# A change to a kernel

A Trainium2 kernel in raw Bass. Each change is traced through the code before it is run; then its result is given, and at the end why.

## The inputs

From the reference program:

~~~python
kernel_name = 'mk_seq_preln_d1_jaxref_r4_43890f'
_drawn_inputs = setup_inputs
def setup_inputs(seed: int=0):
    np.random.seed(seed)
    _w = jnp.asarray
    def _L0_attn_setup():
        import jax, jax.numpy as jnp
        import numpy as np
        HEADS = 32
        key = jax.random.key(seed)
        ks = jax.random.split(key, 5)
        H = 1024
        B, S = (2, 512)
        w_scale = 1.0 / np.sqrt(H)
        return {'x': jax.random.normal(ks[0], (B, S, H), dtype=jnp.float32), 'attn_qkvw': jax.random.normal(ks[1], (H, 3 * H), dtype=jnp.float32) * w_scale, 'attn_qkvb': jax.random.normal(ks[2], (3 * H,), dtype=jnp.float32) * 0.02, 'attn_ow': jax.random.normal(ks[3], (H, H), dtype=jnp.float32) * w_scale, 'attn_ob': jax.random.normal(ks[4], (H,), dtype=jnp.float32) * 0.02}
    _L0_attn_in = _L0_attn_setup()
    def _L0_ffn_setup():
        import jax, jax.numpy as jnp
        import numpy as np
        D = 1024
        F = 2752
        B, S = (4, 512)
        key = jax.random.key(seed)
        k_x, k_g, k_u, k_d = jax.random.split(key, 4)
        scale = 0.02
        return {'x': jax.random.normal(k_x, (B, S, D), dtype=jnp.float32), 'W_gate': jax.random.normal(k_g, (F, D), dtype=jnp.float32) * scale, 'W_up': jax.random.normal(k_u, (F, D), dtype=jnp.float32) * scale, 'W_down': jax.random.normal(k_d, (D, F), dtype=jnp.float32) * scale}
    _L0_ffn_in = _L0_ffn_setup()
    _d = {'L0_attn_x': _L0_attn_in['x'], 'L0_attn_attn_qkvw': _L0_attn_in['attn_qkvw'], 'L0_attn_attn_qkvb': _L0_attn_in['attn_qkvb'], 'L0_attn_attn_ow': _L0_attn_in['attn_ow'], 'L0_attn_attn_ob': _L0_attn_in['attn_ob'], 'L0_ffn_W_gate': _L0_ffn_in['W_gate'], 'L0_ffn_W_up': _L0_ffn_in['W_up'], 'L0_ffn_W_down': _L0_ffn_in['W_down']}
    _x0 = _d['L0_attn_x']
    _d['L0_attn_x'] = jax.random.normal(jax.random.fold_in(jax.random.key(seed), 1), (2, 1024, 1024), dtype=_x0.dtype)
    del _x0
    return _d
def setup_inputs(seed=0):
    import zlib
    import numpy as np
    out = dict(_drawn_inputs(seed))
    spreads = {}
    factors = {'L0_attn_attn_qkvb': 2.756, 'L0_attn_attn_ob': 2.815}
    for name, (base, spread) in spreads.items():
        noise = np.random.default_rng([zlib.crc32(name.encode()), seed]).standard_normal(out[name].shape)
        drawn = base * np.exp(spread * noise) if base else spread * noise
        out[name] = jnp.asarray(drawn.astype(out[name].dtype))
    for name, factor in factors.items():
        out[name] = (out[name] * factor).astype(out[name].dtype)
    return out
~~~

## The kernel

This version passes the check below. Parts that the changes do not touch are left out, as marked.

~~~python
import concourse.bass as bass
from concourse import mybir
from contextlib import ExitStack
B, S, H, HEADS, HD, F = 2, 1024, 1024, 32, 32, 2752
P = 128
KT = H // P
TT = S // P
NF = (F + P - 1) // P
FL = F - (NF - 1) * P
GH = 8
NG = HEADS // GH
ALL = B * HEADS
VW = 66
NPU = 5
LAG = 3
LEAD = 48
PACE = 3
AHEAD = 11
EPS = 1e-5
SCALE = HD ** -0.5
POOL_PL = (1, 4, 7, 10, 13)
NGU = 2 * NF - 1
NW = 3 * NG
PAIRS = NF // 2
ROWS = [slice(0, P)] * (NF - 1) + [slice(P - FL, P)]
def schedule():
    steps, made, later = [], set(), []
    def step(*s):
        steps.append(s)
        made.add(s)
    def defer(units, *s):
        later.append([units, s])
    follow = {}
    def due():
        for d in later:
            d[0] -= 1
        for d in [d for d in later if d[0] <= 0]:
            later.remove(d)
            step(*d[1])
            for units, s in follow.get(d[1][0], lambda *a: ())(*d[1][1:]):
                defer(units, *s)
    def until(*s):
        while s not in made:
            due()
    follow["whi"] = lambda i, n: [(2, ("wlo", i, n))]
    follow["vh"] = lambda g, t: [(1, ("vl", g, t))]
    follow["qh"] = lambda c, what, half: [(1, ("ql", c, what, half))]
    follow["ohi"] = lambda i, n: [(2, ("olo", i, n))]
    follow["cin"] = lambda c, half: [(5, ("cdiv", c, half))]
    follow["cdiv"] = lambda c, half: [(4, ("ch", c, half))]
    follow["ch"] = lambda c, half: [(2, ("cl", c, half))]
    follow["cl"] = lambda c, half: [(2, ("cst", c, half))]
    follow["trh"] = lambda n, t, g: [(1, ("trl", n, t, g))]
    follow["nload"] = lambda n, t: [(8, ("nnorm", n, t))]
    follow["osum"] = lambda n, half: [(1, ("ostat", n)), (1, ("ystore", n))] if half else []
    def transposed(n, t):
        for g in range(2):
            step("tr", n, t, g)
            step("trh", n, t, g)
            step("trl", n, t, g)
    def pair(t0):
        step("norm", t0)
        for t in (t0, t0 + 1):
            if t + 4 < TT:
                step("xload", t + 4)
    loads = [0]
    def loaded(i):
        while loads[0] <= min(i, B * NW - 1):
            n = loads[0]
            if n:
                until("wlo", n - 1, 3)
            step("wload", n)
            for q in range(4):
                defer(5 + q, "whi", n, q)
            loads[0] += 1
    groups = []
    def bank():
        while len(groups) >= 2 and groups[-2] not in made:
            yield None
    def past(g):
        while g >= 2 and ("ctx", GH * (g - 1) - 1, TT - 1, 1) not in made:
            yield None
    def v_group(g):
        loaded(3 * g + 1)
        until("wlo", 3 * g, 3)
        yield from past(g)
        for t in range(TT):
            yield from v_tile(g, t)
        loaded(3 * g + 2)
    def v_tile(g, t):
        yield from bank()
        for k in range(KT):
            step("v", g, t, k)
            if k == KT - 1:
                groups.append(("vl", g, t))
                defer(2, "vh", g, t)
            yield 1.5
    def qk_chunk(c, what):
        i = 3 * (c // 2) + 1 + what
        loaded(i)
        until("wlo", i, 3)
        if c == B * KT - 1 and what == 1:
            step("oload", 0)
        for half in range(2):
            if c == KT - 1 and what == 1 and half == 1:
                until("wlo", NW, 3)
                defer(1, "nload", 1, 0)
                defer(1, "nload", 1, 1)
            yield from bank()
            for k in range(KT):
                step("qk", c, what, half, k)
                if k == KT - 1:
                    groups.append(("ql", c, what, half))
                    defer(2, "qh", c, what, half)
                yield 3
        if c % 2 and not (c == KT - 1 and what == 1):
            loaded(i + 2)
    def turned(t):
        while ("nnorm", 1, t) not in made:
            yield None
        for g in range(2):
            yield from bank()
            step("tr", 1, t, g)
            groups.append(("trl", 1, t, g))
            defer(1, "trh", 1, t, g)
            yield 2
    def second_batch():
        defer(1, "nload", 1, 2)
        defer(1, "nload", 1, 3)
        yield from turned(0)
        yield from turned(1)
        loaded(NW + 1)
        yield from past(NG)
        for t in range(TT):
            yield from v_tile(NG, t)
            if t + 2 < TT:
                yield from turned(t + 2)
                if t + 4 < TT:
                    defer(2, "nload", 1, t + 4)
        loaded(NW + 2)
        yield from qk_chunk(KT, 0)
        yield from qk_chunk(KT, 1)
    def split_o(i):
        for n in range(4):
            defer(1 + n if i == 0 else 4 + n, "ohi", i, n)
    def project(b):
        if b == 0:
            split_o(0)
            while ("ql", B * KT - 1, 1, 1) not in made:
                yield None
            step("boload")
            for n in range(2):
                step("ctload", n)
                step("xrload", n)
                defer(5, "xbo", n)
            for i in range(1, 4):
                while ("olo", i - 1, 3) not in made:
                    yield None
                step("oload", i)
                split_o(i)
                while i == 1 and ("olo", 1, 3) not in made:
                    yield None
        for t in range(TT):
            n = TT * b + t
            for half in range(2):
                while ("olo", 2 * half + 1, 3) not in made:
                    yield None
                yield from bank()
                for k in range(KT):
                    step("o", n, half, k)
                    if k == KT - 1:
                        groups.append(("osum", n, half))
                        defer(2, "osum", n, half)
                    yield 3
                if half == 0 and n + 2 < B * TT:
                    while n + 2 == TT and ("cst", B * KT - 1, 1) not in made:
                        yield None
                    if n:
                        until("ystore", n - 1)
                    step("ctload", n + 2)
                    step("xrload", n + 2)
                    defer(6, "xbo", n + 2)
            if b == 1:
                if t == 0:
                    until("ostat", TT - 1)
                    step("rstd", 2)
                    for m in range(3):
                        defer(1, "nload", 2, m)
                else:
                    until("nnorm", 2, t - 1)
                    transposed(2, t - 1)
                    if t + 2 < TT:
                        defer(1, "nload", 2, t + 2)
                if t in (4, 5):
                    step("gload", t - 4)
    def background():
        for b in range(B):
            if b:
                yield from second_batch()
            for c in range(1, KT):
                if c % 2 == 0:
                    yield from v_group(NG * b + c // 2)
                yield from qk_chunk(KT * b + c, 0)
                yield from qk_chunk(KT * b + c, 1)
        yield from project(0)
    def run(steps_of):
        for _ in steps_of:
            due()
    def load_stack(j):
        if j < ALL:
            while ("qk", j // 4, 1, 1, KT - 1) not in made:
                more()
            for what in range(2):
                for half in range(2):
                    until("ql", j // 4, what, half)
            step("stack", j)
    def scores(j, t, half):
        step("a", j, t, half)
        if t == TT - 1 and half == 1:
            step("mm", j)
            defer(2, "mrow", j)
# ... lines 222 to 239 left out
    run(qk_chunk(0, 1))
    for what in range(2):
        for half in range(2):
            until("ql", 0, what, half)
    step("ones")
    marks = [(0, 96), (190, 960), (238, 1184), (262, 1280), (462, 2144), (512, 2400)]
    def target(s):
        for (s0, w0), (s1, w1) in zip(marks, marks[1:]):
            if s <= s1:
                return w0 + (w1 - w0) * (s - s0) / (s1 - s0)
        return 1e9
    bg, spent = background(), 0
    def more():
        nonlocal spent
        w = next(bg)
        if w is None:
            due()
        else:
            spent += w
        return w
    def fill(s):
        nonlocal spent
        most = spent + 6
        while spent < min(target(s) + 4, most):
            w = next(bg, None)
            if w is None:
                break
            spent += w
# ... lines 268 to 277 left out
    rest, pend, sums, parts = [], [], [], []
    def context(j, t, half):
        if t == 0 and half == 0:
            while ("v", j // GH, TT - 1, KT - 1) not in made:
                more()
            until("vl", j // GH, TT - 1)
        step("ctx", j, t, half)
        if t == TT - 1:
            step("u", j, half)
            if half == 1 and j % 4 == 3:
                sums.append(j // 4)
    def inverse(c):
        step("zin", c)
        defer(6, "zinv", c)
    last = 2 * ALL * TT
    for u in range(last):
        j, t, half = u // 16, u // 2 % TT, u % 2
# ... lines 295 to 301 left out
        if sums and u % 4 == 2:
            c = sums.pop(0)
            inverse(c)
            parts += [(u + 10, c, 0), (u + 30, c, 1)]
        if parts and u >= parts[0][0]:
            _, c, h = parts.pop(0)
            until("zinv", c)
            step("cin", c, h)
            defer(5, "cdiv", c, h)
        if t == 0:
            until("mrow", j)
        step("p", j, t, half)
        rest.append((j, t, half))
        if len(rest) > 1:
# ... lines 316 to 330 left out
    c = sums.pop(0)
    inverse(c)
    for h in range(2):
        defer(12 + h, "cin", c, h)
    run(bg)
    run(project(1))
    while later:
        due()
    transposed(2, TT - 1)
    step("rstd", 3)
    for t in range(TT):
        step("yin", 0, t)
    def gate_up(b, f):
        whats = (0, 1) if f < NF - 1 else (0,)
        order = [(what, half) for half in range(2) for what in whats] if f == 0 else [(what, half) for what in whats for half in range(2)]
        for what, half in order:
            step("g", b, f, what, half)
    def load_gu(i):
        if i < B * NGU:
            step("gload", i)
    def down(b, n, t):
        for half in range(2):
            step("y", b, n, t, half)
        if n == PAIRS - 1:
            step("out", b, t)
    for b in range(B):
        base = NGU * b
        for f in range(NF):
            gate_up(b, f)
            if f == 0:
                load_gu(base + 2)
                if b == 0:
                    step("dload", 0, 0)
                    step("dload", 0, 1)
            if f == NF - 2:
                step("dload", b, NF - 2)
                step("dload", b, NF - 1)
            if f < NF - 1:
                load_gu(base + 2 * f + 3)
                if f < NF - 2:
                    load_gu(base + 2 * f + 4)
            if b == 0 and f in (NF - 4, NF - 3):
                for t in range(2):
                    step(("nload", "nnorm")[f == NF - 3], 3, t)
            if f % 2 == 0 and 2 <= f < NF - 2:
# ... lines 376 to 395 left out
                step("dload", 1, 0)
                step("dload", 1, 1)
        if b == 0:
            load_gu(NGU + 1)
            for t in range(TT):
                step("yin", 1, t)
    return steps
def of_v(g, t):
    return g * TT + t + 1
def of_qk(c, what, half):
    return (c * 2 + what) * 2 + half + 1
def of_tile(j, t, half):
    return (j * TT + t) * 2 + half + 1
def of_split(i):
    return 4 * (i + 1)
def of_part(c, half):
    return 2 * c + half + 1
def of_tr(n, t, g):
    return (n * TT + t) * 2 + g + 1
def of_norm(n, t):
    return n * TT + t + 1
def of_rstd(n, t0=0):
    return t0 // 2 + 1 if n == 0 else TT // 2 + n
def of_o(n, half):
    return 2 * n + half + 1
def of_product(b, f, what, half):
    return b * 2 * NGU + (half * 2 + what if f == 0 else 4 * f + 2 * what + half) + 1
def of_unit(i):
    b, n = divmod(i, NGU)
    return max(of_product(b, n // 2, n % 2, half) for half in range(2))
def of_fh(b, f, half):
    return (b * NF + f) * 2 + half + 1
def of_y(b, n, t, half):
    return ((b * PAIRS + n) * TT + t) * 2 + half + 1
def on_pool(n):
    return n % 16 in POOL_PL
def pool_lows(n):
    return n // 16 * len(POOL_PL) + sum(m < n % 16 for m in POOL_PL)
class Line:
    def __init__(self, engine, sems):
        self.engine, self.sems, self.passed = engine, sems, {}
    def wait_ge(self, name, n):
        if n > self.passed.get(name, 0):
            self.passed[name] = n
            self.engine.wait_ge(self.sems[name], n)
SEMS = ["d_const", "d_w", "g_wh", "v_wl", "p_tr", "a_xh", "v_xl", "v_st", "v_var", "a_sd", "v_rq", "v_n", "d_s", "v_ss",
        "p_v", "a_vh", "v_vl", "p_qk", "a_qh", "v_ql", "d_stg0", "d_stg1", "d_st0", "d_st1", "d_st2",
        "p_a", "v_mx", "v_mm", "p_m", "v_mh", "v_ml", "d_m0", "d_m1", "p_st", "a_p", "a_ph", "g_pl", "v_pl", "p_pv",
        "a_u", "d_u0", "d_u1", "d_z0", "d_z1", "v_r", "d_r0", "d_r1", "d_c0", "d_c1", "g_cs", "a_ch", "v_cl", "d_cs",
        "d_o", "g_oh", "v_ol", "d_bo", "d_ct0", "d_ct1", "d_ct2", "d_xr0", "d_xr1", "d_xr2", "g_xr", "p_o", "v_o", "v_os",
        "d_ys0", "d_ys1", "d_ys2", "d_yi", "d_g0", "d_g1", "a_gh", "v_gl", "d_d", "g_dh", "g_dl",
        "p_g", "a_sg", "v_h", "a_hh", "a_top", "v_hl", "p_y", "v_y", "d_out", "v_one"] + [f"d_x{t}" for t in range(4)] + [f"d_n{t}" for t in range(TT)]
def program(nc, x, wqkv, bqkv, wo, bo, wg, wu, wd, ident, out):
    f32, f32r = mybir.dt.float32, mybir.dt.float32r
    ALU, ACT, AX = mybir.AluOpType, mybir.ActivationFunctionType, mybir.AxisListType
    ctx = ExitStack()
    with ctx:
        s = {name: ctx.enter_context(nc.semaphore(name)) for name in SEMS}
        ps = [ctx.enter_context(nc.psum_tensor(f"ps{i}", [P, 512], f32)) for i in range(8)]
        def sb(name, shape, dt=f32):
            return ctx.enter_context(nc.sbuf_tensor(name, shape, dt))
        base = -(-nc.sbuf_base // 32) * 32
        xh = sb("xh", [P, KT, S], f32r)
        xl = sb("xl", [P, KT, S], f32r)
# ... lines 460 to 469 left out
        def at(name, kb, shape, dt=f32, start=None):
            return nc.alloc_sbuf_tensor_at(name, shape, dt, offset=(zone if start is None else start) + int(1024 * kb))
# ... lines 472 to 474 left out
        stg = [at(f"stg{i}", 40 + 4 * i, [P, 2, 512], f32r) for i in range(2)]
# ... lines 476 to 480 left out
        uu = [at(f"uu{i}", 92 + 4 * i, [65, S]) for i in range(2)]
# ... lines 482 to 484 left out
        ca, cb, cr = ([at(f"{n}{i}", (135, 72)[i] + k, [P, 512]) for i in range(2)] for n, k in (("ca", 0), ("cb", 2), ("cr", 4)))
        ch, cl = ([at(f"{n}{i}", (135, 72)[i] + k, [P, 512], f32r) for i in range(2)] for n, k in (("ch", 2), ("cl", 4)))
# ... lines 487 to 491 left out
                3: [at(f"turn3_{t}", (136, 44)[t % 2], [P, H]) for t in range(TT)]}
        ct = [at(f"ct{i}", 8 * i, [P, 2, KT, P], f32r) for i in range(3)]
        xr = [at(f"xr{i}", (24, 28, 44)[i], [P, H]) for i in range(3)]
        oraw = at("oraw", 32, [P, KT, 256])
        bo_b = at("bo_b", 40, [P, H])
        y = at("y", 0, [P, TT, H])
        graw = [at(f"graw{i}", 32 + 4 * i, [P, KT, P]) for i in range(2)]
# ... lines 499 to 510 left out
        def internal(name, shape):
            return nc.dram_tensor(name, shape, f32, kind="Internal").ap()
        q_d = internal("q_d", (ALL, 96, S))
        k_d = internal("k_d", (ALL, 96, S))
        c_d = internal("c_d", (2, B * H, S))
        z_d = internal("z_d", (ALL, S))
        r_d = internal("r_d", (ALL, S))
# ... lines 518 to 520 left out
        def halves(half):
            return slice(512 * half, 512 * half + 512)
        def tile_of(t):
            return slice(P * t, P * t + P)
        def down_slot(b, f):
            return f % 3 if f < NF - 1 else 3 + b
# ... lines 527 to 530 left out
            def product3(dst, ah, al, bh, bl, k, last):
                e.matmul(dst, ah, bh, start=(k == 0), stop=False)
                e.matmul(dst, al, bh, start=False, stop=False)
                return e.matmul(dst, ah, bl, start=False, stop=last)
# ... lines 535 to 680 left out
        def act_program(e):
            act = Line(e, s)
            for what, *at_ in plan:
# ... lines 684 to 691 left out
                elif what == "trh":
# ... lines 693 to 699 left out
                    if n == 2:
                        act.wait_ge("p_pv", of_tile(ALL - 1, TT - 1, 1))
                        act.wait_ge("p_st", of_tile(ALL - 1, TT - 1, 1))
                        for i in range(2):
                            act.wait_ge(f"d_u{i}", 48 * ALL // 2)
                            act.wait_ge(f"d_m{i}", 32 * ALL // 2)
                        act.wait_ge("d_cs", 32 * of_part(B * KT - 1, 1))
                    elif n == 3:
# ... lines 708 to 720 left out
                elif what == "qh":
# ... lines 722 to 724 left out
                    act.wait_ge("p_qk", n)
                    act.wait_ge("d_const", 32)
                    act.wait_ge("p_tr", of_tr(c // KT, TT - 1, 1))
                    act.wait_ge(f"d_stg{sl}", 192 * ((n - 1) // 2))
                    bias = bqkv_c[:, KT * kind + c % KT:KT * kind + c % KT + 1]
                    e.activation(stg[sl][:, 0, :], ps[6 + bank_of["qk", c, kind, half]][:, :], ACT.Identity, bias=bias).then_inc(s["a_qh"], 1)
                elif what == "ones":
# ... lines 732 to 740 left out
                elif what == "u":
                    j, half = at_
                    act.wait_ge("p_pv", of_tile(j, TT - 1, half))
                    act.wait_ge(f"d_u{j % 2}", 48 * (j // 2))
                    e.activation(uu[j % 2][:, halves(half)], ps[4 + half][0:65, :], ACT.Copy).then_inc(s["a_u"], 1)
                elif what == "ch":
                    c, half = at_
# ... lines 748 to 783 left out
        def dve_program(e):
# ... lines 785 to 801 left out
            for what, *at_ in plan:
# ... lines 803 to 860 left out
                    e.tensor_tensor(wl[:, sl, z], wraw[:, z, :], wh[:, sl, z], ALU.subtract).then_inc(s["v_wl"], 1)
# ... lines 862 to 915 left out
                elif what == "olo":
                    i, n = at_
                    k, z = slice(2 * n, 2 * n + 2), slice(256 * i, 256 * i + 256)
                    dve.wait_ge("g_oh", i * 4 + n + 1)
                    e.tensor_tensor(xl[:, k, z], oraw[:, k, :], xh[:, k, z], ALU.subtract).then_inc(s["v_ol"], 1)
                elif what == "osum":
                    n, half = at_
                    z = halves(half)
# ... lines 924 to 952 left out
        def pool_program(e):
            pool = Line(e, s)
            for what, *at_ in plan:
# ... lines 956 to 973 left out
                elif what == "cdiv":
                    c, half = at_
                    n = of_part(c, half)
                    i = int(n == 2 * B * KT)
                    pool.wait_ge(f"d_c{i}", 96 if i else 96 * n)
                    e.tensor_tensor(ca[i][:, :], ca[i][:, :], cb[i][:, :], ALU.add).then_inc(s["g_cs"], 1)
                    pool.wait_ge("g_cs", 2 * n - 1)
                    e.tensor_tensor(ca[i][:, :], ca[i][:, :], cr[i][:, :], ALU.mult).then_inc(s["g_cs"], 1)
                elif what == "ohi":
                    i, n = at_
                    k, z = slice(2 * n, 2 * n + 2), slice(256 * i, 256 * i + 256)
                    pool.wait_ge("d_o", 16 * (i + 1))
                    pool.wait_ge("p_qk", of_qk(B * KT - 1, 1, 1))
                    pool.wait_ge("p_v", of_v(B * NG - 1, TT - 1))
                    e.tensor_scalar(xh[:, k, z], oraw[:, k, :], 1.0, 0.0, ALU.mult, ALU.add).then_inc(s["g_oh"], 1)
                elif what == "xbo":
                    n, = at_
                    pool.wait_ge(f"d_xr{n % 3}", 16 * (n // 3 + 1))
                    pool.wait_ge("d_bo", 16)
                    e.tensor_tensor(xr[n % 3][:, :], xr[n % 3][:, :], bo_b[:, :], ALU.add).then_inc(s["g_xr"], 1)
# ... lines 994 to 1008 left out
        def sp_program(e):
            sp = Line(e, s)
            def copy(dst, src, name):
                dst, src = (a.bitcast(f32) if a.dtype == f32r else a for a in (dst, src))
                e.dma_start(dst, src).then_inc(s[name], 16)
            copy(idt[:, :], ident, "d_const")
            copy(bqkv_c[:, :], bqkv, "d_const")
            for what, *at_ in plan:
# ... lines 1017 to 1024 left out
                elif what == "nload":
                    n, t = at_
                    if n == 1:
                        if t < 2:
                            sp.wait_ge("v_wl", of_split(NW))
                        elif t < 4:
                            sp.wait_ge(f"d_stg{t % 2}", 192 * (of_qk(KT - 1, 1, 1) // 2))
                        else:
                            sp.wait_ge("p_tr", of_tr(1, t - 2, 1))
                        src = x[1, tile_of(t), :]
# ... lines 1035 to 1053 left out
                        sp.wait_ge("p_tr", of_tr(1, 1, 1))
                    g, kind = divmod(i % NW, 3)
                    copy(wraw[:, :, :], wqkv[(2, 0, 1)[kind], g], "d_w")
                elif what == "ql":
                    c, kind, half = at_
                    n = of_qk(c, kind, half)
                    sl = (n - 1) % 2
                    sp.wait_ge("v_ql", n)
                    dst, three = (q_d, (0, 0, 1)) if kind == 0 else (k_d, (0, 1, 0))
                    for r, part in enumerate(three):
                        for h in range(4):
                            copy(dst[4 * c + h, HD * r:HD * r + HD, halves(half)], stg[sl][HD * h:HD * h + HD, part, :], f"d_stg{sl}")
                elif what == "stack":
                    j, = at_
                    m = of_qk(j // 4, 1, 1)
                    sp.wait_ge("d_stg0", 192 * (m // 2))
                    sp.wait_ge("d_stg1", 192 * (m // 2))
                    sp.wait_ge("p_st", of_tile(j - 3, TT - 1, 1) if j >= 3 else 0)
                    copy(qst[j % 3][0:96, :], q_d[j], f"d_st{j % 3}")
                    copy(kst[j % 3][0:96, :], k_d[j], f"d_st{j % 3}")
                elif what == "mrow":
                    j, = at_
                    sp.wait_ge("v_ml", j + 1)
                    copy(qst[j % 3][96:97, :], mh[:, j % 2, :], f"d_m{j % 2}")
                    copy(qst[j % 3][97:98, :], ml[:, j % 2, :], f"d_m{j % 2}")
                elif what == "u":
                    j, half = at_
                    if half == 1:
                        sp.wait_ge("a_u", 2 * (j + 1))
                        copy(c_d[0, HD * j:HD * j + HD, :], uu[j % 2][0:HD, :], f"d_u{j % 2}")
                        copy(c_d[1, HD * j:HD * j + HD, :], uu[j % 2][HD:2 * HD, :], f"d_u{j % 2}")
                        copy(z_d[j:j + 1, :], uu[j % 2][64:65, :], f"d_u{j % 2}")
                elif what == "zin":
                    c, = at_
                    for i in range(2):
                        sp.wait_ge(f"d_u{i}", 48 * (4 * c + 4) // 2)
                    sp.wait_ge(f"d_r{c % 2}", 16 * (c // 2))
                    copy(zt[c % 2][:, :], z_d[4 * c:4 * c + 4, :].rearrange("h (a n) -> (h a) n", n=HD), f"d_z{c % 2}")
                elif what == "zinv":
                    c, = at_
                    sp.wait_ge("v_r", c + 1)
                    copy(r_d[4 * c:4 * c + 4, :].rearrange("h (a n) -> (h a) n", n=HD), zt[c % 2][:, :], f"d_r{c % 2}")
                elif what == "cin":
# ... lines 1097 to 1104 left out
                        sp.wait_ge("v_ss", TT)
                    copy(ca[i][:, :], c_d[0, z, q], f"d_c{i}")
                    copy(cb[i][:, :], c_d[1, z, q], f"d_c{i}")
                    for h in range(4):
                        copy(cr[i][HD * h:HD * h + HD, :], r_d[4 * c + h, q].partition_broadcast(HD), f"d_c{i}")
                elif what == "cst":
                    c, half = at_
                    n = of_part(c, half)
# ... lines 1113 to 1115 left out
                    copy(n_d[1, z, q], cl[i][:, :], "d_cs")
                elif what == "oload":
                    i, = at_
                    sp.wait_ge("v_wl", of_split(B * NW - 1))
                    sp.wait_ge("v_ol", 4 * i)
                    copy(oraw[:, :, :], wo[i], "d_o")
                elif what == "boload":
                    for i in range(2):
                        sp.wait_ge(f"d_stg{i}", 192 * (of_qk(B * KT - 1, 1, 1) // 2))
                    copy(bo_b[:, :], bo.partition_broadcast(P), "d_bo")
                elif what == "ctload":
                    n, = at_
# ... lines 1128 to 1137 left out
                elif what == "xrload":
# ... lines 1139 to 1141 left out
                        sp.wait_ge(f"d_ys{n % 3}", 16 * (n // 3))
                        sp.wait_ge("v_os", n - 2)
                    elif n == 2:
                        for i in range(2):
                            sp.wait_ge(f"d_stg{i}", 192 * (of_qk(B * KT - 1, 1, 1) // 2))
                    else:
                        sp.wait_ge("p_qk", of_qk(B * KT - 1, 1, 1))
                        sp.wait_ge("p_v", of_v(B * NG - 1, TT - 1))
# ... lines 1150 to 1162 left out
                        sp.wait_ge(f"d_ys{i}", 16 * len(range(i, B * TT, 3)))
                    sp.wait_ge("v_os", B * TT)
                    copy(y[:, t, :], y_d[b, tile_of(t), :], "d_yi")
                elif what == "gload":
                    u, = at_
                    if u >= 2:
                        sp.wait_ge("v_gl", u - 1)
# ... lines 1170 to 1189 left out
        for step in plan:
# ... lines 1191 to 1206 left out
def kernel(L0_attn_x, L0_attn_attn_qkvw, L0_attn_attn_qkvb, L0_attn_attn_ow, L0_attn_attn_ob,
# ... lines 1208 to 1214 left out
    def rows_first(w):
        return c(w.reshape(-1, P, KT, P).transpose(0, 3, 2, 1))
# ... lines 1217 to 1228 left out
    args = [nc.dram_tensor(f"in_{n}", a.shape, mybir.dt.from_np(a.dtype), kind="ExternalInput").ap() for n, a in arrays.items()]
    args.append(nc.dram_tensor("out_0", (B, S, H), mybir.dt.float32, kind="ExternalOutput").ap())
# ... lines 1231 to 1234 left out
~~~

## The check

Each version is built for the chip and then run in the instruction-level simulator with its race detector on. The run must end, and the outputs must be finite and agree with the reference within bounds. A version can fail by a data race, a semaphore race, a deadlock, NaN or inf, wrong values, a read of memory that it has not written, or a refusal by the build. The simulator fills memory that was never written with NaN and refuses most reads of bytes that still belong to an earlier tile.

## Change 1, to the kernel above

~~~diff
--- before.py
+++ after.py
@@ -45,11 +45,16 @@
     follow["whi"] = lambda i, n: [(2, ("wlo", i, n))]
     follow["vh"] = lambda g, t: [(1, ("vl", g, t))]
     follow["qh"] = lambda c, what, half: [(1, ("ql", c, what, half))]
+    follow["ql"] = lambda c, what, half: [(2, ("qkst", c, what, half))]
+    follow["mrow"] = lambda j: [(1, ("mst", j))]
+    follow["zinv"] = lambda c: [(2, ("rst", c))]
+    follow["oload"] = lambda i: [(6 + n, ("ohi", i, n)) for n in range(4)]
+    follow["boload"] = lambda: [(8, ("xbo", 0)), (11, ("xbo", 1))]
     follow["ohi"] = lambda i, n: [(2, ("olo", i, n))]
-    follow["cin"] = lambda c, half: [(5, ("cdiv", c, half))]
-    follow["cdiv"] = lambda c, half: [(4, ("ch", c, half))]
+    follow["cin"] = lambda c, half: [(14 if c < B * KT - 1 else 6, ("cdiv", c, half))]
+    follow["cdiv"] = lambda c, half: [(5, ("ch", c, half))]
     follow["ch"] = lambda c, half: [(2, ("cl", c, half))]
-    follow["cl"] = lambda c, half: [(2, ("cst", c, half))]
+    follow["cl"] = lambda c, half: [(3, ("cst", c, half))]
     follow["trh"] = lambda n, t, g: [(1, ("trl", n, t, g))]
     follow["nload"] = lambda n, t: [(8, ("nnorm", n, t))]
     follow["osum"] = lambda n, half: [(1, ("ostat", n)), (1, ("ystore", n))] if half else []
@@ -136,50 +141,59 @@
             if t + 2 < TT:
                 yield from turned(t + 2)
                 if t + 4 < TT:
-                    defer(2, "nload", 1, t + 4)
+                    defer(4, "nload", 1, t + 4)
         loaded(NW + 2)
         yield from qk_chunk(KT, 0)
         yield from qk_chunk(KT, 1)
-    def split_o(i):
+    def split_o(i, units):
         for n in range(4):
-            defer(1 + n if i == 0 else 4 + n, "ohi", i, n)
+            defer(units + n, "ohi", i, n)
     def project(b):
         if b == 0:
-            split_o(0)
-            while ("ql", B * KT - 1, 1, 1) not in made:
+            split_o(0, 1)
+            while ("qkst", B * KT - 1, 1, 1) not in made:
                 yield None
-            step("boload")
-            for n in range(2):
-                step("ctload", n)
-                step("xrload", n)
-                defer(5, "xbo", n)
-            for i in range(1, 4):
-                while ("olo", i - 1, 3) not in made:
-                    yield None
-                step("oload", i)
-                split_o(i)
-                while i == 1 and ("olo", 1, 3) not in made:
-                    yield None
+            defer(3, "oload", 1)
+            defer(6, "xrload", 0)
+            defer(8, "ctload", 0)
+            defer(16, "xrload", 1)
+            defer(18, "ctload", 1)
+            while ("olo", 0, 3) not in made:
+                yield None
+            defer(3, "oload", 2)
+            while ("olo", 1, 3) not in made:
+                yield None
+            defer(3, "oload", 3)
         for t in range(TT):
             n = TT * b + t
             for half in range(2):
                 while ("olo", 2 * half + 1, 3) not in made:
                     yield None
+                if n == 0 and half == 1:
+                    defer(3, "boload")
                 yield from bank()
                 for k in range(KT):
                     step("o", n, half, k)
                     if k == KT - 1:
                         groups.append(("osum", n, half))
-                        defer(2, "osum", n, half)
+                        if n:
+                            defer(2, "osum", n, half)
                     yield 3
-                if half == 0 and n + 2 < B * TT:
+                if n == 0 and half == 1:
+                    while ("xbo", 0) not in made:
+                        yield None
+                    step("osum", 0, 0)
+                    defer(1, "osum", 0, 1)
+                if n == 0 and half == 0:
+                    continue
+                if half == (n == 0) and n + 2 < B * TT:
                     while n + 2 == TT and ("cst", B * KT - 1, 1) not in made:
                         yield None
-                    if n:
-                        until("ystore", n - 1)
-                    step("ctload", n + 2)
-                    step("xrload", n + 2)
-                    defer(6, "xbo", n + 2)
+                    while n and ("ystore", n - 1) not in made:
+                        yield None
+                    defer(2, "ctload", n + 2)
+                    defer(3, "xrload", n + 2)
+                    defer(12, "xbo", n + 2)
             if b == 1:
                 if t == 0:
                     until("ostat", TT - 1)
@@ -191,8 +205,10 @@
                     transposed(2, t - 1)
                     if t + 2 < TT:
                         defer(1, "nload", 2, t + 2)
-                if t in (4, 5):
-                    step("gload", t - 4)
+                if t in (3, 4):
+                    step("gin", t - 3)
+                if t in (5, 6):
+                    step("gload", t - 5)
     def background():
         for b in range(B):
             if b:
@@ -212,7 +228,7 @@
                 more()
             for what in range(2):
                 for half in range(2):
-                    until("ql", j // 4, what, half)
+                    until("qkst", j // 4, what, half)
             step("stack", j)
     def scores(j, t, half):
         step("a", j, t, half)
@@ -240,7 +256,7 @@
     run(qk_chunk(0, 1))
     for what in range(2):
         for half in range(2):
-            until("ql", 0, what, half)
+            until("qkst", 0, what, half)
     step("ones")
     marks = [(0, 96), (190, 960), (238, 1184), (262, 1280), (462, 2144), (512, 2400)]
     def target(s):
@@ -284,9 +300,12 @@
         step("ctx", j, t, half)
         if t == TT - 1:
             step("u", j, half)
-            if half == 1 and j % 4 == 3:
-                sums.append(j // 4)
+            if half == 1:
+                defer(2, "ust", j)
+                if j % 4 == 3:
+                    sums.append(j // 4)
     def inverse(c):
+        until("ust", 4 * c + 3)
         step("zin", c)
         defer(6, "zinv", c)
     last = 2 * ALL * TT
@@ -302,14 +321,13 @@
         if sums and u % 4 == 2:
             c = sums.pop(0)
             inverse(c)
-            parts += [(u + 10, c, 0), (u + 30, c, 1)]
+            parts += [(u + 9, c, 0), (u + 40, c, 1)]
         if parts and u >= parts[0][0]:
             _, c, h = parts.pop(0)
-            until("zinv", c)
-            step("cin", c, h)
-            defer(5, "cdiv", c, h)
+            until("rst", c)
+            defer(1, "cin", c, h)
         if t == 0:
-            until("mrow", j)
+            until("mst", j)
         step("p", j, t, half)
         rest.append((j, t, half))
         if len(rest) > 1:
@@ -331,12 +349,14 @@
     c = sums.pop(0)
     inverse(c)
     for h in range(2):
-        defer(12 + h, "cin", c, h)
+        defer(13 + h, "cin", c, h)
     run(bg)
     run(project(1))
     while later:
         due()
     transposed(2, TT - 1)
+    step("gin", 2)
+    step("gload", 2)
     step("rstd", 3)
     for t in range(TT):
         step("yin", 0, t)
@@ -347,6 +367,7 @@
             step("g", b, f, what, half)
     def load_gu(i):
         if i < B * NGU:
+            step("gin", i)
             step("gload", i)
     def down(b, n, t):
         for half in range(2):
@@ -357,11 +378,9 @@
         base = NGU * b
         for f in range(NF):
             gate_up(b, f)
-            if f == 0:
-                load_gu(base + 2)
-                if b == 0:
-                    step("dload", 0, 0)
-                    step("dload", 0, 1)
+            if f == 0 and b == 0:
+                step("dload", 0, 0)
+                step("dload", 0, 1)
             if f == NF - 2:
                 step("dload", b, NF - 2)
                 step("dload", b, NF - 1)
@@ -369,6 +388,11 @@
                 load_gu(base + 2 * f + 3)
                 if f < NF - 2:
                     load_gu(base + 2 * f + 4)
+                elif b == 0:
+                    step("gin", NGU + 1)
+            if b and f == 0:
+                for t in range(TT):
+                    step("yin", 1, t)
             if b == 0 and f in (NF - 4, NF - 3):
                 for t in range(2):
                     step(("nload", "nnorm")[f == NF - 3], 3, t)
@@ -396,9 +420,8 @@
                 step("dload", 1, 0)
                 step("dload", 1, 1)
         if b == 0:
-            load_gu(NGU + 1)
-            for t in range(TT):
-                step("yin", 1, t)
+            step("gload", NGU + 1)
+            load_gu(NGU + 2)
     return steps
 def of_v(g, t):
     return g * TT + t + 1
@@ -442,7 +465,7 @@
         "p_v", "a_vh", "v_vl", "p_qk", "a_qh", "v_ql", "d_stg0", "d_stg1", "d_st0", "d_st1", "d_st2",
         "p_a", "v_mx", "v_mm", "p_m", "v_mh", "v_ml", "d_m0", "d_m1", "p_st", "a_p", "a_ph", "g_pl", "v_pl", "p_pv",
         "a_u", "d_u0", "d_u1", "d_z0", "d_z1", "v_r", "d_r0", "d_r1", "d_c0", "d_c1", "g_cs", "a_ch", "v_cl", "d_cs",
-        "d_o", "g_oh", "v_ol", "d_bo", "d_ct0", "d_ct1", "d_ct2", "d_xr0", "d_xr1", "d_xr2", "g_xr", "p_o", "v_o", "v_os",
+        "d_o0", "d_o1", "g_oh", "v_ol", "d_bo", "d_ct0", "d_ct1", "d_ct2", "d_xr0", "d_xr1", "d_xr2", "g_xr", "p_o", "v_o", "v_os",
         "d_ys0", "d_ys1", "d_ys2", "d_yi", "d_g0", "d_g1", "a_gh", "v_gl", "d_d", "g_dh", "g_dl",
         "p_g", "a_sg", "v_h", "a_hh", "a_top", "v_hl", "p_y", "v_y", "d_out", "v_one"] + [f"d_x{t}" for t in range(4)] + [f"d_n{t}" for t in range(TT)]
 def program(nc, x, wqkv, bqkv, wo, bo, wg, wu, wd, ident, out):
@@ -492,7 +515,7 @@
                 3: [at(f"turn3_{t}", (136, 44)[t % 2], [P, H]) for t in range(TT)]}
         ct = [at(f"ct{i}", 8 * i, [P, 2, KT, P], f32r) for i in range(3)]
         xr = [at(f"xr{i}", (24, 28, 44)[i], [P, H]) for i in range(3)]
-        oraw = at("oraw", 32, [P, KT, 256])
+        oraw = [at(f"oraw{i}", 32 + 8 * i, [P, KT, 256]) for i in range(2)]
         bo_b = at("bo_b", 40, [P, H])
         y = at("y", 0, [P, TT, H])
         graw = [at(f"graw{i}", 32 + 4 * i, [P, KT, P]) for i in range(2)]
@@ -701,7 +724,7 @@
                         act.wait_ge("p_pv", of_tile(ALL - 1, TT - 1, 1))
                         act.wait_ge("p_st", of_tile(ALL - 1, TT - 1, 1))
                         for i in range(2):
-                            act.wait_ge(f"d_u{i}", 48 * ALL // 2)
+                            act.wait_ge(f"d_u{i}", 32 * ALL // 2)
                             act.wait_ge(f"d_m{i}", 32 * ALL // 2)
                         act.wait_ge("d_cs", 32 * of_part(B * KT - 1, 1))
                     elif n == 3:
@@ -725,7 +748,7 @@
                     act.wait_ge("p_qk", n)
                     act.wait_ge("d_const", 32)
                     act.wait_ge("p_tr", of_tr(c // KT, TT - 1, 1))
-                    act.wait_ge(f"d_stg{sl}", 192 * ((n - 1) // 2))
+                    act.wait_ge(f"d_stg{sl}", 48 * ((n - 1) // 2))
                     bias = bqkv_c[:, KT * kind + c % KT:KT * kind + c % KT + 1]
                     e.activation(stg[sl][:, 0, :], ps[6 + bank_of["qk", c, kind, half]][:, :], ACT.Identity, bias=bias).then_inc(s["a_qh"], 1)
                 elif what == "ones":
@@ -741,7 +764,7 @@
                 elif what == "u":
                     j, half = at_
                     act.wait_ge("p_pv", of_tile(j, TT - 1, half))
-                    act.wait_ge(f"d_u{j % 2}", 48 * (j // 2))
+                    act.wait_ge(f"d_u{j % 2}", 32 * (j // 2))
                     e.activation(uu[j % 2][:, halves(half)], ps[4 + half][0:65, :], ACT.Copy).then_inc(s["a_u"], 1)
                 elif what == "ch":
                     c, half = at_
@@ -917,7 +940,7 @@
                     i, n = at_
                     k, z = slice(2 * n, 2 * n + 2), slice(256 * i, 256 * i + 256)
                     dve.wait_ge("g_oh", i * 4 + n + 1)
-                    e.tensor_tensor(xl[:, k, z], oraw[:, k, :], xh[:, k, z], ALU.subtract).then_inc(s["v_ol"], 1)
+                    e.tensor_tensor(xl[:, k, z], oraw[i % 2][:, k, :], xh[:, k, z], ALU.subtract).then_inc(s["v_ol"], 1)
                 elif what == "osum":
                     n, half = at_
                     z = halves(half)
@@ -975,17 +998,17 @@
                     c, half = at_
                     n = of_part(c, half)
                     i = int(n == 2 * B * KT)
-                    pool.wait_ge(f"d_c{i}", 96 if i else 96 * n)
+                    pool.wait_ge(f"d_c{i}", 48 if i else 48 * n)
                     e.tensor_tensor(ca[i][:, :], ca[i][:, :], cb[i][:, :], ALU.add).then_inc(s["g_cs"], 1)
                     pool.wait_ge("g_cs", 2 * n - 1)
                     e.tensor_tensor(ca[i][:, :], ca[i][:, :], cr[i][:, :], ALU.mult).then_inc(s["g_cs"], 1)
                 elif what == "ohi":
                     i, n = at_
                     k, z = slice(2 * n, 2 * n + 2), slice(256 * i, 256 * i + 256)
-                    pool.wait_ge("d_o", 16 * (i + 1))
+                    pool.wait_ge(f"d_o{i % 2}", 16 * (i // 2 + 1))
                     pool.wait_ge("p_qk", of_qk(B * KT - 1, 1, 1))
                     pool.wait_ge("p_v", of_v(B * NG - 1, TT - 1))
-                    e.tensor_scalar(xh[:, k, z], oraw[:, k, :], 1.0, 0.0, ALU.mult, ALU.add).then_inc(s["g_oh"], 1)
+                    e.tensor_scalar(xh[:, k, z], oraw[i % 2][:, k, :], 1.0, 0.0, ALU.mult, ALU.add).then_inc(s["g_oh"], 1)
                 elif what == "xbo":
                     n, = at_
                     pool.wait_ge(f"d_xr{n % 3}", 16 * (n // 3 + 1))
@@ -1028,7 +1051,7 @@
                         if t < 2:
                             sp.wait_ge("v_wl", of_split(NW))
                         elif t < 4:
-                            sp.wait_ge(f"d_stg{t % 2}", 192 * (of_qk(KT - 1, 1, 1) // 2))
+                            sp.wait_ge(f"d_stg{t % 2}", 48 * (of_qk(KT - 1, 1, 1) // 2))
                         else:
                             sp.wait_ge("p_tr", of_tr(1, t - 2, 1))
                         src = x[1, tile_of(t), :]
@@ -1054,42 +1077,39 @@
                         sp.wait_ge("p_tr", of_tr(1, 1, 1))
                     g, kind = divmod(i % NW, 3)
                     copy(wraw[:, :, :], wqkv[(2, 0, 1)[kind], g], "d_w")
-                elif what == "ql":
+                elif what == "qkst":
                     c, kind, half = at_
                     n = of_qk(c, kind, half)
                     sl = (n - 1) % 2
                     sp.wait_ge("v_ql", n)
                     dst, three = (q_d, (0, 0, 1)) if kind == 0 else (k_d, (0, 1, 0))
                     for r, part in enumerate(three):
-                        for h in range(4):
-                            copy(dst[4 * c + h, HD * r:HD * r + HD, halves(half)], stg[sl][HD * h:HD * h + HD, part, :], f"d_stg{sl}")
+                        copy(dst[4 * c:4 * c + 4, HD * r:HD * r + HD, halves(half)], stg[sl][:, part, :], f"d_stg{sl}")
                 elif what == "stack":
                     j, = at_
                     m = of_qk(j // 4, 1, 1)
-                    sp.wait_ge("d_stg0", 192 * (m // 2))
-                    sp.wait_ge("d_stg1", 192 * (m // 2))
+                    sp.wait_ge("d_stg0", 48 * (m // 2))
+                    sp.wait_ge("d_stg1", 48 * (m // 2))
                     sp.wait_ge("p_st", of_tile(j - 3, TT - 1, 1) if j >= 3 else 0)
                     copy(qst[j % 3][0:96, :], q_d[j], f"d_st{j % 3}")
                     copy(kst[j % 3][0:96, :], k_d[j], f"d_st{j % 3}")
-                elif what == "mrow":
+                elif what == "mst":
                     j, = at_
                     sp.wait_ge("v_ml", j + 1)
                     copy(qst[j % 3][96:97, :], mh[:, j % 2, :], f"d_m{j % 2}")
                     copy(qst[j % 3][97:98, :], ml[:, j % 2, :], f"d_m{j % 2}")
-                elif what == "u":
-                    j, half = at_
-                    if half == 1:
-                        sp.wait_ge("a_u", 2 * (j + 1))
-                        copy(c_d[0, HD * j:HD * j + HD, :], uu[j % 2][0:HD, :], f"d_u{j % 2}")
-                        copy(c_d[1, HD * j:HD * j + HD, :], uu[j % 2][HD:2 * HD, :], f"d_u{j % 2}")
-                        copy(z_d[j:j + 1, :], uu[j % 2][64:65, :], f"d_u{j % 2}")
+                elif what == "ust":
+                    j, = at_
+                    sp.wait_ge("a_u", 2 * (j + 1))
+                    copy(c_d[:, HD * j:HD * j + HD, :], uu[j % 2][0:2 * HD, :], f"d_u{j % 2}")
+                    copy(z_d[j:j + 1, :], uu[j % 2][64:65, :], f"d_u{j % 2}")
                 elif what == "zin":
                     c, = at_
                     for i in range(2):
-                        sp.wait_ge(f"d_u{i}", 48 * (4 * c + 4) // 2)
+                        sp.wait_ge(f"d_u{i}", 32 * (4 * c + 4) // 2)
                     sp.wait_ge(f"d_r{c % 2}", 16 * (c // 2))
                     copy(zt[c % 2][:, :], z_d[4 * c:4 * c + 4, :].rearrange("h (a n) -> (h a) n", n=HD), f"d_z{c % 2}")
-                elif what == "zinv":
+                elif what == "rst":
                     c, = at_
                     sp.wait_ge("v_r", c + 1)
                     copy(r_d[4 * c:4 * c + 4, :].rearrange("h (a n) -> (h a) n", n=HD), zt[c % 2][:, :], f"d_r{c % 2}")
@@ -1105,8 +1125,7 @@
                         sp.wait_ge("v_ss", TT)
                     copy(ca[i][:, :], c_d[0, z, q], f"d_c{i}")
                     copy(cb[i][:, :], c_d[1, z, q], f"d_c{i}")
-                    for h in range(4):
-                        copy(cr[i][HD * h:HD * h + HD, :], r_d[4 * c + h, q].partition_broadcast(HD), f"d_c{i}")
+                    copy(cr[i][:, :], r_d[4 * c:4 * c + 4, q].unsqueeze(1).broadcast_to((4, HD, 512)), f"d_c{i}")
                 elif what == "cst":
                     c, half = at_
                     n = of_part(c, half)
@@ -1116,12 +1135,16 @@
                     copy(n_d[1, z, q], cl[i][:, :], "d_cs")
                 elif what == "oload":
                     i, = at_
-                    sp.wait_ge("v_wl", of_split(B * NW - 1))
-                    sp.wait_ge("v_ol", 4 * i)
-                    copy(oraw[:, :, :], wo[i], "d_o")
+                    if i == 0:
+                        sp.wait_ge("v_wl", of_split(B * NW - 1))
+                    elif i == 1:
+                        for n in range(2):
+                            sp.wait_ge(f"d_stg{n}", 48 * (of_qk(B * KT - 1, 1, 1) // 2))
+                    else:
+                        sp.wait_ge("v_ol", 4 * (i - 1))
+                    copy(oraw[i % 2][:, :, :], wo[i], f"d_o{i % 2}")
                 elif what == "boload":
-                    for i in range(2):
-                        sp.wait_ge(f"d_stg{i}", 192 * (of_qk(B * KT - 1, 1, 1) // 2))
+                    sp.wait_ge("v_ol", 16)
                     copy(bo_b[:, :], bo.partition_broadcast(P), "d_bo")
                 elif what == "ctload":
                     n, = at_
@@ -1142,8 +1165,7 @@
                         sp.wait_ge(f"d_ys{n % 3}", 16 * (n // 3))
                         sp.wait_ge("v_os", n - 2)
                     elif n == 2:
-                        for i in range(2):
-                            sp.wait_ge(f"d_stg{i}", 192 * (of_qk(B * KT - 1, 1, 1) // 2))
+                        sp.wait_ge("v_ol", 16)
                     else:
                         sp.wait_ge("p_qk", of_qk(B * KT - 1, 1, 1))
                         sp.wait_ge("p_v", of_v(B * NG - 1, TT - 1))
@@ -1163,7 +1185,7 @@
                         sp.wait_ge(f"d_ys{i}", 16 * len(range(i, B * TT, 3)))
                     sp.wait_ge("v_os", B * TT)
                     copy(y[:, t, :], y_d[b, tile_of(t), :], "d_yi")
-                elif what == "gload":
+                elif what == "gin":
                     u, = at_
                     if u >= 2:
                         sp.wait_ge("v_gl", u - 1)
~~~

### Trace

1. Hunks in order.
 - `follow`: SP stores become steps `qkst`, `mst`, `rst`; `oload` and `boload` gain followers; `cin`/`cdiv`/`cl` delays grow.
 - Second batch: `nload` is deferred by 4.
 - `split_o`/`project`: `oload` 1 to 3, `boload`, `ctload`, `xrload`, `xbo` are deferred; `osum` 0 is held back; `gin` is split from `gload`.
 - Callers use `qkst`, `mst`, `rst`, `ust`; `parts` moves to u+9 and u+40.
 - `gload` 2 and NGU+2 move earlier; `yin` 1 moves later.
 - `d_o` becomes `d_o0`/`d_o1`; `oraw` becomes two 8 KiB slots at 32 and 40.
 - `d_stg` goes from 192 to 48, `d_u` from 48 to 32, `d_c` from 96 to 48, as DMAs merge.
 - `cr` is loaded by one broadcast DMA; `oload`, `boload` and `xrload` 2 get new waits; SP handles `gin`.

2. Do the merged counts match? `qkst` issues three copies, so 48 per visit. ACT for n=3 waits `48 * ((n - 1) // 2)` = 48, and `stack` with m=4 waits 96 per slot, two visits each. `ust` issues two copies: j=2 waits 32; `zin` c=0 waits 64 per parity, from j=0,2 and j=1,3; the end wait is 1024 from 32 visits. `cin` issues ca, cb, cr: 48. All agree.

3. Do merged patterns keep their elements? `stg[sl][:, part, :]` partition 32h+d meets `dst[4c+h, 32r+d]`. Rows 0..63 of `uu` meet `c_d[0]` then `c_d[1]`. `cr` partition 32h+d takes `r_d[4c+h]`. Dim 0 steps one row on the SBUF side. The two sides have unlike ranks with equal element counts and order; whether the builder takes that is not printed.

4. Do the new steps always appear? `ql`, `mrow` and `zinv` are deferred in the printed code, so `due()` runs their followers. `step("oload", 0)` is direct and gets no follower, but `split_o(0, 1)` defers its four `ohi`. `ust` is deferred before `inverse` demands it.

5. Can a later `cin` precede the earlier `cst`? The chain is 14+5+2+3 = 24 dues after `cin`, and halves are 31 and 33 u apart. With about one due per u this fits. For c=15, `cin` comes 13 dues after `zin`; the second half uses buffer 1.

6. `oraw1` bytes 40..48 KiB were `stg0`/`stg1`. `oload` 1 waits `d_stg{n}` for all 64 parts: 48*32 = 1536 on each slot, closed. `bo_b` (40..44) and `xr2` (44..48) wait `v_ol` 16, after every `oraw` read. `boload` is deferred only after `("olo", 3, 3)` is in the plan, so SP does not block on its own later step.

7. Are the four splits still in order? The counters assume it: `dve.wait_ge("g_oh", i * 4 + n + 1)` and `sp.wait_ge("v_ol", 4 * (i - 1))`. The old code deferred nothing of weight i until `("olo", i - 1, 3)` was made. Now `oload` 2 waits only for `("olo", 0, 3)`, and each `oload` brings `ohi` at 6+n. Nothing in the schedule makes `ohi(2, 0)` follow `ohi(1, 3)`.

8. Counting dues from entry into `project(0)`: `ohi(0, n)` comes at 1..4, so `olo(0, 3)` at 6. The last `qh` was deferred by 2 before the final `yield 3`. With one due between that yield and entry, `qh` is at 1, `ql` at 2, `qkst` at 4. `oload` 1 is then deferred at 4 and made at 7; `oload` 2 is deferred at 6 and made at 9.
 - `ohi(1, n)`: 13, 14, 15, 16.
 - `ohi(2, n)`: 15, 16, 17, 18.
 Pool order: (1,0) (1,1) (1,2) (2,0) (1,3) (2,1) (2,2) (2,3). The `olo` steps repeat it two dues later.

9. How far does this depend on the omitted driver lines? `marks` has 2144 at s=462. Background work before `project` is 7*96 + 30*48 + 32 = 2144, so entry falls there. With `fill` at integer s, s=460 allows spending up to 2139.36 (spent 2141), s=461 allows 2143.68 (spent 2144), and s=462 enters. One due per s gives step 8. Two dues per s, with one resume per s, give `qkst` seen at 4 and `olo(0, 3)` at 6: again a gap of 2. Calling `fill` every half s could give a gap of 3, where (1,3) comes just before (2,0) and order survives. Gaps 0, 1 and 2 interleave.

10. Does the swap harm `g_oh`? `ohi(2, 0)` makes 8 and `ohi(1, 3)` makes 9. `olo(1, 3)` asks only 8, which by itself would admit the wrong producer. But DVE's earlier `olo(2, 0)` waits 9, so `ohi(1, 3)` is already done. That suspicion closes for this order.

11. Does the swap harm `v_ol`? DVE increments: (1,0)=5, (1,1)=6, (1,2)=7, (2,0)=8, (1,3)=9. `oload` 3 waits `v_ol` 4*(3-1) = 8, then writes `oraw[1]`. At 8, `olo(1, 3)` has not been counted, and it still reads `oraw[1][:, 6:8, :]`. Plan position does not help: the step follows `olo(1, 3)`, but SP and DVE are separate engines. The Trainium skill's architecture page says engines synchronise only through semaphores. An intervening `mst` wait on a later `v_ml` could order them by chance; the window is about three dues, while `mst` comes once per head. In general the DMA write and the DVE read are unordered.

12. Is `oload` 2 itself safe? It waits `v_ol` 4, and all four `olo(0, n)` precede any other. `d_o0` is raised to 32 only after 16 was consumed. Closed.

13. Holding back `osum` 0: group (0,1) uses the other bank, since `bank()` looks two groups back; n=1 starts after `step("osum", 0, 0)`. `xbo` comes in order 0, 1 (three dues later), 2 (twelve). `ystore(n - 1)` is required before `xrload` n+2 reuses its slot.

14. `gin` u waits `v_gl` u-1, which covers the split of u-2 in the same `graw` slot; gin 44 waits 43, `gload` 42 being made at f=19. `gload` 2 and NGU+2 need three resident units, the number already live after each `gate_up` and its loads while f < NF - 2. The slots' addresses and ACT waits are left out. `yin` 1 still precedes any `y` of batch 1.

15. Weighing: counts, patterns and most moved waits hold. The one open fault is the overlap of weights 1 and 2, which makes `v_ol` 8 stand for the wrong four reads and lets `oload` 3 overwrite `oraw[1]` under DVE. It depends on the omitted pacing, but the more natural pacings give a gap below 3. The forecast is a data race on `oraw1`, with moderate confidence.

Verdict before the run: it fails with a data race (chance of passing: 42 in 100).

### Result

The version deadlocked.

~~~text
DeadlockException: Deadlock detected!
simulate(): machine quiescent with 52 timeline(s) still parked — deadlock:
  core 0 I-20931: parked on SemWait { wait: SyncWait { sync_type: semaphore, id: 133, ant_name: Some("p_st"), wait_mode: sem_ge_imm, wait_value: Some(392), wait_reg: None }, receive_overhead_ns: 4 }
  core 0 I-26506: parked on SemWait { wait: SyncWait { sync_type: semaphore, id: 196, ant_name: Some("d_n3"), wait_mode: sem_ge_imm, wait_value: Some(16), wait_reg: None }, receive_overhead_ns: 7 }
  core 0 I-31599: parked on SemWait { wait: SyncWait { sync_type: semaphore, id: 101, ant_name: Some("d_w"), wait_mode: sem_ge_imm, wait_value: Some(224), wait_reg: None }, receive_overhead_ns: 8 }
[cut]
~~~

## Trying a fix

The message is cut. `d_n3` 16 needs `nload` (1, 3), which waits `d_stg1` at 48 * (32 // 2) = 768. The last 48 come from `qkst` (7, 1, 1), n=32, slot 1. Its store used to sit in `ql`; the `follow["ql"]` line puts it two dues later. `defer(1, "nload", 1, 3)` falls before it, so SP waits for its own later step. `d_w` 224 is load 13, stuck behind that; `p_st` 392 is head 24, tile 3, half 1. The `nload` must follow `qkst`: at most five dues after entry (`qh` 2, `ql` 1, `qkst` 2), so six cures it. Waiting in `second_batch` would also serve, but holds transposes 0 and 1. Step 7's overlapping `oload` 1 and 2 is mended too.

~~~diff
--- before.py
+++ after.py
@@ -131,6 +131,6 @@
             yield 2
     def second_batch():
-        defer(1, "nload", 1, 2)
-        defer(1, "nload", 1, 3)
+        defer(6, "nload", 1, 2)
+        defer(6, "nload", 1, 3)
         yield from turned(0)
         yield from turned(1)
@@ -159,10 +159,8 @@
             defer(16, "xrload", 1)
             defer(18, "ctload", 1)
-            while ("olo", 0, 3) not in made:
-                yield None
-            defer(3, "oload", 2)
-            while ("olo", 1, 3) not in made:
-                yield None
-            defer(3, "oload", 3)
+            for i in range(2, 4):
+                while ("oload", i - 1) not in made or ("olo", i - 2, 3) not in made:
+                    yield None
+                defer(4, "oload", i)
         for t in range(TT):
             n = TT * b + t
~~~

Six dues put both `nload` steps after the last `qkst` at any pacing. Four dues between an `oload` and the next put `ohi` (i, 0) at 10, after `ohi` (i - 1, 3) at 9, so `v_ol` 8 again counts weight 1 whole. No semaphore count or address changes. The risk is a later fault hidden by the deadlock: the merged patterns, the spacing of `cin` and `cst`, or the third resident unit of `gload`, whose lines are left out. Chance of passing: 73 in 100.

The patched version passed the check.

The patched version passed, which bears out the late store. Its first hunk cures the deadlock and gives up a few dues of lead for two `nload` steps. The `oload` hunk keeps weights apart at any pacing, perhaps more order than needed. No run showed the overlap called "mended too", which rests on left-out driver lines, and none tested that hunk alone. The patched version was not run on a chip.

## Why change 1 failed

The deciding rule comes from the code: SP walks one plan in order, so a wait placed before the step that issues a store it counts never ends.

Before the change the same delay of 1 was protected by the shorter chain, with the store inside `ql`, three dues after the chunk's last matmul.

A chip would hang too: the Trainium skill's DMA page says a DMA's semaphore wait happens on the issuing sequencer before dispatch.

The trace in hindsight. No step visited the wait for `nload` 1,2 and 1,3. Steps 2 and 6 checked the other `d_stg` counts. Step 4 asked "Do the new steps always appear?", testing existence and not their place in SP's plan against waits on them. Writing `qh` 2, `ql` 3, `qkst` 5 beside `defer(1, "nload", 1, 3)` would have shown the danger. Step 15's "The one open fault" was therefore false: this wait was open too, and it decided the run.

Step 8's "one due between that yield and entry" was assumed. If chunk 7's end is paced alike, the first kernel refutes it: `nload` would fall at due 2, before the `ql` store at 3. Its pass needs at least two dues, and this deadlock at most three. With two or three, and one due per resume of `project`, `oload` 2 trails `oload` 1 by three or four dues, so `ohi(1, 3)` precedes `ohi(2, 0)`; two dues between with step 9's two dues per resume would still give a gap of 2.

The race on `oraw1` in steps 9 to 11 and 15 is thus likely absent at the kernel's own pacing, though the deadlock ended the run before it could show. The patched version spaces those loads as well, so its pass does not settle the question.

To carry over. When a DMA issue moves to a later step of one in-order queue, list every wait on that same queue that needs the moved DMA, by its semaphore's count or through another engine. Compare the deferral totals, so that none of these waits is placed ahead of the moved issue; a wait whose count earlier DMAs already fill may stay ahead.
